# A change to a kernel

A Trainium2 kernel in raw Bass. Each change is traced through the code before it is run; then its result is given, and at the end why.

## The inputs

From the reference program:

~~~python
kernel_name = 'mk_seq_postln_d1_jaxref_r8_6734e9'
~~~

The reference program's inputs, by name, type and shape:

~~~text
L0_attn_x: float32 [8, 256, 128]
L0_attn_Wq: float32 [128, 128]
L0_attn_bq: float32 [128]
L0_attn_Wk: float32 [128, 8]
L0_attn_bk: float32 [8]
L0_attn_Wv: float32 [128, 8]
L0_attn_bv: float32 [8]
L0_attn_Wo: float32 [128, 128]
L0_attn_bo: float32 [128]
L0_ffn_g1: float32 [128]
L0_ffn_g2: float32 [128]
L0_ffn_wq: float32 [128, 1024]
L0_ffn_wk: float32 [128, 256]
L0_ffn_wv: float32 [128, 256]
L0_ffn_wo: float32 [1024, 128]
L0_ffn_router_w: float32 [128, 8]
L0_ffn_router_b: float32 [8]
L0_ffn_w1: float32 [8, 128, 256]
L0_ffn_w2: float32 [8, 128, 256]
L0_ffn_w3: float32 [8, 256, 128]
~~~

## The kernel

This version passes the check below. Parts that the changes do not touch are left out, as marked.

~~~python
from contextlib import ExitStack
import numpy as np
import concourse.bass as bass
from concourse import mybir
F32 = mybir.dt.float32
F32R = mybir.dt.float32r
BF16 = mybir.dt.bfloat16
ALU = mybir.AluOpType
ACT = mybir.ActivationFunctionType
AX = mybir.AxisListType
P = 128
NB, T, C = 8, 256, 128
NT = T // P
NTILES = NB * NT
H = 16
DA = C // H
DB = 64
HKV = 4
G = H // HKV
# ... lines 20 to 24 left out
PASSES = [(0, NB0 * NT), (NB0 * NT, NTILES)]
# ... lines 26 to 40 left out
CHUNKS = [(DIAG0, 0), (DIAG0, 1), (OFF, 0), (DIAG1, 0), (OFF, 1), (DIAG1, 1)]
KINDS_A = [DIAG0, OFF, DIAG1]
CHUNKS_A = [(kind, half) for kind in KINDS_A for half in range(2)]
NCH = len(CHUNKS)
ORDER = [("TA", "tv0"), ("TA", "tv1"), ("MA", "am0"), ("MA", "am1"), ("MB", "bm0"), ("MB", "bm1"),
         ("TA", "ot0"), ("TA", "ot1"), ("SB", "bv0"), ("MA", "am2"), ("MA", "am3"), ("TA", "ao0"), ("TA", "ao1"),
         ("MB", "bm2"), ("MB", "bm3"), ("SB", "bv1"), ("SB", "sm0"), ("MA", "am4"), ("MA", "am5"),
         ("MB", "bm4"), ("MB", "bm5"), ("SB", "bv2"), ("MA", "am6"), ("MA", "am7"), ("MA", "nm0"), ("PB", "bx"),
         ("TB", "bo0"), ("TB", "bo1"), ("MA", "am8"), ("MA", "am9"), ("MB", "bm6"), ("MB", "bm7"),
         ("PB", "p00"), ("PB", "p01"), ("PB", "p02"), ("SB", "bv3"), ("SB", "sm1"),
         ("MA", "am10"), ("MA", "am11"), ("MA", "nm1"), ("MB", "bm8"), ("MB", "bm9"),
         ("PB", "p10"), ("PB", "p11"), ("PB", "p12"), ("PA", "ax"), ("MB", "bm10"), ("MB", "bm11"), ("MB", "nmT"),
         ("PA", "qkv"), ("TB", "xfT"), ("SA", "av0"), ("PB", "r00"), ("PB", "r01"), ("PB", "r02"), ("TB", "lg"),
         ("PB", "r10"), ("PB", "r11"), ("PB", "r12"), ("SA", "av1"),
         ("PA", "qT0"), ("PA", "qT1"), ("PA", "kT0"), ("PA", "kT1")]
AHEAD = {"PA": 4, "MA": 3, "SA": 3, "TA": 2, "PB": 2, "MB": 1, "SB": 0, "TB": -1}
# ... lines 57 to 66 stand in the diff
    def __init__(self, banks):
        self.banks, self.at = banks, {}
        for step in range(FIRST, NB):
            for stage, name in ORDER:
                if stage in stages(step):
                    for at, n in IN_STEP.get(step, {}).get(name, [(step, name)]):
                        self.add(at, n)
        for n in range(NG + 1):
            for at, name in BETWEEN.get((n, 0), []) + [(NB, f"ht{n - 1}")] * (n > 0) \
                    + [(NB, f"xg{n + 1}")] * (n + 1 < NG) + [(NB, f"dn{n - 2}")] * (n > 1) + BETWEEN.get((n, 1), []):
                self.add(at, name)
        self.add(NB, f"dn{NG - 1}")
    def add(self, step, name):
        self.at[step, name] = len(self.at)
    def bank(self, step, name):
        return self.at[step, name] % self.banks
    def full(self, step, name):
        return self.at[step, name] + 1
    def freed(self, step, name):
        return self.at[step, name] // self.banks
# ... lines 87 to 105 left out
    before = np.tile(np.tri(E, k=-1, dtype=np.float32).reshape(1, -1), (P, 1))
# ... lines 107 to 126 left out
CHAIN_A, CHAIN_B = 2 * NT + 4, 2 + 4
# ... lines 128 to 137 left out
def build(nc, x, Wq, bq, Wk, bk, Wv, bv, Wo, bo, g1, g2, wq, wk, wv, wo, router_w, router_b,
          w1, w2, w3, cf, cb, out):
    with ExitStack() as ctx:
# ... lines 141 to 150 left out
        def sem(name):
            return ctx.enter_context(nc.semaphore(name))
# ... lines 153 to 165 left out
        before = cft[:, CF_BEFORE:CF_BEFORE + E * E].rearrange("p (e f) -> p e f", e=E)
# ... lines 167 to 177 left out
        wqkv = sb("wqkv", [P, (H + 2 * HKV) * DB])
        wob = sb("wob", [P, H * DB // P, C])
        g1b = sb("g1b", [P, C])
        g2b = sb("g2b", [P, C])
# ... lines 182 to 210 left out
        pvs = sb("pvs", [P, NT, 512])
# ... lines 212 to 216 left out
        pvb = [sb(f"pvb{u}", [P, HKV // 2, NT, 512]) for u in range(2)]
        smb = sb("smb", [P, NT, 512])
        flat2 = sb("flat2", [P, E * HID])
        flat0, flat1 = (b[:, :, :, :].rearrange("p a b c -> p (a b c)") for b in pvb)
# ... lines 221 to 230 left out
              flat1[:, 0:COUNT[1] * C].rearrange("p (t c) -> p t c", c=C)]
        ysb = flat_q[:, COUNT[0] * C:COUNT[0] * C + 4 * C].rearrange("p (a t c) -> p a t c", a=2, c=C)
        xgT = [xT_a, xT_b]
        flat_p = [pt[:, i].rearrange("p h t -> p (h t)") for i in range(2)]
        yg = [flat_p[i][:, 0:(hi - lo) * C].rearrange("p (t c) -> p t c", c=C) for i, (lo, hi) in enumerate(PASSES)]
        gated, hid = (flat2[:, 1024 * i:1024 * (i + 1)].rearrange("p (a t n) -> p a t n", a=2, t=2) for i in range(2))
        hidT = pvs[:, :, :].rearrange("p a (t k c) -> p a t k c", t=2, k=HK)
# ... lines 238 to 243 stand in the diff
        junk = sb("junk", [P, NT, C])
        xn = sb("xn", [P, NT, C])
        xf = sb("xf", [P, NT, C])
        xfT = sb("xfT", [P, T])
        one_row = xf[0:1, 0, :]
        class Root:
            def __init__(self, name):
                self.ss, self.v, self.ln, self.r0, self.a, self.r = (
                    sb(f"{name}_{x}", [P, NT]) for x in ("ss", "v", "ln", "r0", "a", "r"))
        root_a, root_p, root_t = Root("root_a"), Root("root_p"), Root("root_t")
# ... lines 254 to 271 left out
        fits, score = (late[:, at:at + 2 * NTILES].rearrange("p (k t) -> p k t", k=2) for at in (736, 1220))
        inv_t = sb("inv_t", [P, 512 // RG])
        wy, wx = (late[:, at:at + NTILES] for at in (768, 784))
# ... lines 275 to 300 left out
        full = sem("full")
# ... lines 302 to 309 left out
        hi_in = sem("hi_in")
        kz_in = sem("kz_in")
        chain_k = sem("chain_k")
        chain_o = sem("chain_o")
        r_dma = [sem("r_dma0"), sem("r_dma1")]
        n_dma = sem("n_dma")
        s_dma = sem("s_dma")
# ... lines 317 to 323 stand in the diff
        r0_a, r0_p, r0_t = sem("r0_a"), sem("r0_p"), sem("r0_t")
        x1_in = sem("x1_in")
        z_in = sem("z_in")
        xf_in = sem("xf_in")
        xfa_in = sem("xfa_in")
        out_dma = sem("out_dma")
        def pt_b(kind):
# ... lines 331 to 342 left out
        def filled(eng, s, name):
            eng.wait_ge(full, RING.full(s, name))
            return RING.bank(s, name)
        block = ctx.enter_context(nc.Block())
        @block.sync
        def _(sp):
# ... lines 349 to 360 left out
            for to, of in ((wqkv[:, 0:H * DB], wq), (wqkv[:, H * DB:QB], wk), (wqkv[:, QB:], wv),
                           (rw[:, :], router_w),
                           (g1b[:, :], g1[None, :].broadcast_to([P, C])),
                           (g2b[:, :], g2[None, :].broadcast_to([P, C])),
                           (wob[:, :, :], wo.rearrange("(j p) c -> p j c", p=P))):
                nc.sync.dma_start(to, of).then_inc(wb_in, 16)
# ... lines 367 to 372 left out
            def divisors(s):
# ... lines 374 to 376 left out
                for b in range(2):
                    nc.sync.dma_start(oT[DB * b:DB * (b + 1)].rearrange("p k t g c -> p (k t g c)"),
# ... lines 379 to 385 left out
            for s in range(FIRST, NB):
# ... lines 387 to 391 left out
                if "TB" in on:
# ... lines 393 to 395 left out
                if "SB" in on and s < NB - 1:
                    emptied(sp, s, "sm1")
# ... lines 398 to 407 left out
            sp.wait_ge(oT_in, 1 + NB - 1)
# ... lines 409 to 419 left out
        def _(pool):
            nc.gpsimd.memset(bias[:, :], 0.0).then_inc(prep, 1)
            nc.gpsimd.memset(ones3[:, :], 0.0).then_inc(zeroed, 1)
            nc.gpsimd.memset(oT[:, 0, 0, 0, 0:1], 0.0).then_inc(oT_in, 1)
# ... lines 424 to 429 left out
            for u in range(2):
                ins = nc.gpsimd.memset(va[u][:, :, DA:DA + 1], 1.0)
            ins.then_inc(prep, 1)
# ... lines 433 to 465 left out
            def keep_inputs(lo, hi, src):
                for k in range(lo, hi):
                    ins = nc.gpsimd.tensor_tensor(src[:, k - lo, :], src[:, k - lo, :],
                                                  wx[:, k:k + 1].broadcast_to([P, C]), ALU.mult)
                ins.then_inc(keep_in, 1)
# ... lines 471 to 473 left out
            for s in range(FIRST, NB):
                on, u, m = stages(s), s % 2, s - 1
                if "TB" in on:
                    pool.wait_ge(b_dma, 32 * s)
                    for k in range(HKV // 2):
                        ins = nc.gpsimd.tensor_tensor(
                            oT[:, k], pvb[1 - u][:, k, :, :].rearrange("p t (g c) -> p t g c", g=G), oT[:, k], ALU.mult)
                    ins.then_inc(oT_in, 1)
# ... lines 482 to 493 left out
                if "PB" in on:
                    pool.wait_ge(add_in, 6 * (s + 2) + 6)
                    if "SB" in on:
                        pool.wait_ge(full, RING.full(s, "sm1"))
                    nc.gpsimd.tensor_copy(vb[u][:, :, :, :].rearrange("p t k d -> p t (k d)"), qkr[:, :, QB:]) \
                        .then_inc(v_in, 1)
                if s == ROUTED[0]:
                    pool.wait_ge(xfa_in, NB0)
# ... lines 502 to 506 left out
                if "TB" in on:
                    pool.wait_ge(xf_in, m + 1)
                    nc.gpsimd.tensor_copy(xf_all[:, NT * m:NT * (m + 1), :], xf[:, :, :]).then_inc(xfa_in, 1)
            lo, hi = PASSES[1]
            pool.wait_ge(xfa_in, NB - 1)
            pool.wait_ge(xf_in, NB)
            scatter(1, lo, hi - NT, xf_all[:, lo:, :])
            scatter(1, hi - NT, hi, xf)
# ... lines 515 to 517 left out
            keep_inputs(hi - NT, hi, xf)
# ... lines 519 to 530 left out
        def _(pe):
            order = iter(RING.at)
# ... lines 533 to 590 left out
            def turn_values(s):
                for t in range(NT):
# ... lines 593 to 596 left out
                    for b in range(4):
                        mm = nc.tensor.transpose(o[:, P * b:P * (b + 1)], pvs[:, t, P * b:P * (b + 1)], ident)
# ... lines 599 to 645 left out
                        (qta[:, (i - 4) // 2, P:], kta[:, 2 * (i % 2):2 * (i % 2) + 2, :])
                    nc.tensor.matmul(o, q, k, start=False, stop=True, skip_group_check=True).then_inc(full, 1)
            def max_rows_a(s, t):
                if "MA" in stages(s):
                    o = fill(s, f"nm{t}")
                    emptied(pe, s, ("am3", "am11")[t])
                    nc.tensor.transpose(o[0:H, 0:P], rmax_a[:, H * t:H * (t + 1)], ident).then_inc(full, 1)
# ... lines 653 to 662 stand in the diff
                o = fill(s, "xfT")
                pe.wait_ge(xf_in, s)
                for t in range(NT):
                    mm = nc.tensor.transpose(o[:, P * t:P * (t + 1)], xf[:, t, :], ident)
                mm.then_inc(full, 1)
            def logits(s):
                o = fill(s, "lg")
                emptied(pe, s, "xfT")
                for t in range(NT):
                    nc.tensor.matmul(o[:, E * t:E * (t + 1)], xfT[:, P * t:P * (t + 1)], rw[:, :],
# ... lines 673 to 699 left out
            def wide_weights(s, qt):
                pe.wait_ge(probs_b, s * E_B + (2, NCH)[qt])
                for k in range(HKV // 2):
                    o = fill(s, f"ws{qt}{k}")
                    blocks = [DIAG0] if qt == 0 else [OFF, DIAG1]
                    for j, kind in enumerate(blocks):
                        for b in range(2):
                            hk = 2 * k + b
                            mm = nc.tensor.matmul(o[DB * b:DB * (b + 1), :], ones_f[:, 0:DB],
                                                  pt_b(kind)[:, G * hk:G * (hk + 1), :], start=j == 0,
                                                  stop=j == len(blocks) - 1, tile_position=(0, DB * b))
                    mm.then_inc(full, 1)
            def scores(s, pair):
# ... lines 713 to 716 left out
                banks = [[ps_st[:, c % 2, b, :].rearrange("p (h t) -> p h t", h=G) for b in range(2)] for c in chunks]
                for c, o in zip(chunks, banks):
                    kind, half = CHUNKS[c]
# ... lines 720 to 724 left out
                    for b in range(2):
                        hk = 2 * half + b
                        nc.tensor.matmul(o[b], top_row if kind == OFF else add_row,
                                         nrow[:, G * hk:G * (hk + 1), P * qt:P * (qt + 1)], start=True, stop=False)
                for c, o in zip(chunks, banks):
                    kind, half = CHUNKS[c]
                    kt, qt = BLOCKS[kind]
                    kk, qq = slice(P * kt, P * (kt + 1)), slice(P * qt, P * (qt + 1))
                    for kl, ql in ((False, False), (True, False), (False, True)):
                        for b in range(2):
                            rows = slice(DB * b, DB * (b + 1))
                            k = klo[u][rows, half, kk] if kl else kdiag[u][rows, half, b, kk]
                            q = (qlo if ql else qhi)[u][rows, half::2, qq]
# ... lines 738 to 756 left out
            def values(s, i):
# ... lines 758 to 763 left out
                for j, (kind, kt) in enumerate(blocks):
                    for b in range(2):
                        hk = 2 * pair + b
                        mm = nc.tensor.matmul(o[DB * b:DB * (b + 1), :], vb[s % 2][:, kt, hk, :],
                                              pt_b(kind)[:, G * hk:G * (hk + 1), :], start=j == 0,
                                              stop=j == len(blocks) - 1, tile_position=(0, DB * b))
                mm.then_inc(full, 1)
            def weights(s, qt):
# ... lines 772 to 778 left out
                for j, kind in enumerate(blocks):
                    for hk in range(HKV):
                        mm = nc.tensor.matmul(o[RG * hk:RG * (hk + 1), :], ones_f[:, 0:RG],
                                              pt_b(kind)[:, G * hk:G * (hk + 1), :], start=j == 0,
                                              stop=j == len(blocks) - 1, tile_position=(0, RG * hk))
                mm.then_inc(full, 1)
            def project(s, t):
                if t == 0:
                    emptied(pe, s, "bx")
                for i in range(3):
                    o = fill(s, f"p{t}{i}")
                    nc.tensor.matmul(o, xT_b[:, P * t:P * (t + 1)], wqkv[:, 512 * i:512 * (i + 1)],
# ... lines 791 to 799 left out
            def step(s):
# ... lines 801 to 834 left out
                scores(s, 1)
                maxima_a(s, 4, 6)
                maxima(s, 4, 6)
                values(s, 2)
                maxima_a(s, 6, 8)
                max_rows_a(s, 0)
                scores(s, 2)
# ... lines 842 to 848 stand in the diff
                if "PB" in on:
                    project(s, 0)
                if s == NB - 1:
                    turn_slots(0, *GROUPS[0])
# ... lines 853 to 858 stand in the diff
                maxima_a(s, 10, 12)
                max_rows_a(s, 1)
                maxima(s, 8, 10)
                if "PB" in on:
                    project(s, 1)
                if "PA" in on:
                    n = s + AHEAD["PA"]
# ... lines 866 to 873 left out
                if "TB" in on and s < NB - 1:
# ... lines 875 to 882 left out
                if "TB" in on and s < NB - 1:
# ... lines 884 to 899 left out
            def find_experts(n):
                tiles = [tile for _, g in GROUPS[n:n + 2] for tile in g]
                if tiles:
                    pe.wait_ge(map_in, GROUPS[min(n + 1, NG - 1)][0] + 1)
                    _, at = nc.values_load_multi_w_load_instructions(
                        tmap[0:1, tiles[0]:tiles[-1] + 1], engines=[mybir.EngineType.PE],
                        min_val=0, max_val=(E - 1) * HID)
                    expert.update(zip(tiles, at))
# ... lines 908 to 924 left out
            def down(n, g):
                emptied(pe, NB, f"ht{n}")
                o = fill(NB, f"dn{n}")
                for t, tile in enumerate(g):
                    at = expert.pop(tile)
                    for k in range(HK):
                        mm = nc.tensor.matmul(o[:, C * t:C * (t + 1)], hidT[:, n % 2, t, k, :],
                                              w3_flat[:, bass.ds(at + C * k, C)], start=k == 0, stop=k == HK - 1)
                mm.then_inc(full, 1)
            def between(n, half):
                for at, name in BETWEEN.get((n, half), []):
                    if name == "cnt1":
# ... lines 937 to 944 stand in the diff
                        logits(at)
            pe.wait_ge(w12_in, 32)
            pe.wait_ge(w3_in, 16)
            pe.wait_ge(probs_b, NB * E_B)
            for n, (i, g) in enumerate(GROUPS):
                up(n, i, g)
# ... lines 951 to 964 left out
        def _(dve):
            def newton(root, chain, at):
                nc.vector.tensor_tensor(root.a[:, :], root.r0[:, :], root.r0[:, :], ALU.mult).then_inc(chain, 1)
                dve.wait_ge(chain, at + 1)
                nc.vector.tensor_tensor(root.a[:, :], root.a[:, :], root.v[:, :], ALU.mult).then_inc(chain, 1)
                dve.wait_ge(chain, at + 2)
                nc.vector.tensor_scalar(root.a[:, :], root.a[:, :], -0.5, 1.5, ALU.mult, ALU.add).then_inc(chain, 1)
                dve.wait_ge(chain, at + 3)
                nc.vector.tensor_tensor(root.r[:, :], root.r0[:, :], root.a[:, :], ALU.mult).then_inc(chain, 1)
                dve.wait_ge(chain, at + 4)
            def mean_square(src, root, chain, at, var):
                for t in range(NT):
                    nc.vector.tensor_tensor_reduce(junk[:, t, :], src[:, t, :], src[:, t, :], 1.0, 0.0, ALU.mult,
                                                   ALU.add, root.ss[:, t:t + 1]).then_inc(chain, 1)
                dve.wait_ge(chain, at + 2)
                nc.vector.tensor_scalar(root.v[:, :], root.ss[:, :], 1.0 / C, EPS_RMS, ALU.mult, ALU.add) \
                    .then_inc(var, 1)
# ... lines 982 to 995 left out
            def reduce_rows(s, name, lo, hi, heads_of):
                for i in range(lo, hi):
                    b = filled(dve, s, f"{name}{i}")
# ... lines 999 to 1012 left out
            def rotate_a(s):
                n = s + AHEAD["PA"]
                b = filled(dve, s, "qkv")
# ... lines 1016 to 1023 left out
                half = DA // 2
                nc.vector.tensor_tensor(heads(m1, 0, DA), heads(src, 0, DA), tab(0, 0, DA), ALU.mult)
                nc.vector.tensor_tensor(heads(m2, 0, half), heads(src, half, DA), tab(1, 0, half), ALU.mult)
                nc.vector.tensor_tensor(heads(m2, half, DA), heads(src, 0, half), tab(1, half, DA), ALU.mult) \
# ... lines 1028 to 1033 left out
            def normalise_a(s):
                m = s + AHEAD["TA"]
                for t in range(NT):
                    b = filled(dve, s, f"tv{t}")
# ... lines 1038 to 1040 left out
                    nc.vector.tensor_tensor(oa_tok[:, t, :, :], o[:, :, 0:DA],
                                            rda[:, t, :].unsqueeze(2).broadcast_to([P, H, DA]),
                                            ALU.mult).then_inc(free[b], 1)
            def residual_a(s):
# ... lines 1045 to 1049 left out
                for t in range(NT):
                    b = filled(dve, s, f"ao{t}")
# ... lines 1052 to 1062 left out
            def layernorm_a(s):
                m = s + AHEAD["TA"]
                dve.wait_ge(r0_a, m + 1)
                newton(root_a, chain_a, CHAIN_A * m + 2 * NT)
                for t in range(NT):
                    ins = nc.vector.tensor_scalar(x1_all[:, NT * m + t, :], y_a[:, t, :], mv[:, t, 0:1],
                                                  root_a.r[:, t:t + 1], ALU.subtract, ALU.mult)
                ins.then_inc(x1_in, 1)
                dve.wait_ge(x1_in, m + 1)
            def rotate(s, t):
                n = s + AHEAD["PB"]
                for i in range(3):
                    b = filled(dve, s, f"p{t}{i}")
                    at = 6 * n + (3 * t + i)
                    if at > 1:
                        dve.wait_ge(add_in, at - 1)
                    if at % 6 == 0 and n:
                        dve.wait_ge(v_in, n)
                    w, nh = (512, 8) if i < 2 else (HKV * DB, HKV)
                    half = DB // 2
# ... lines 1083 to 1089 left out
                    nc.vector.tensor_tensor(heads(qkr[:, t, 512 * i:512 * i + w], 0, DB), heads(src, 0, DB),
                                            tab(0, 0, DB), ALU.mult)
                    nc.vector.tensor_tensor(heads(m2, 0, half), heads(src, half, DB), tab(1, 0, half), ALU.mult)
                    nc.vector.tensor_tensor(heads(m2, half, DB), heads(src, 0, half), tab(1, half, DB),
                                            ALU.mult).then_inc(free[b], 1)
            def split(s, t):
                u, n = s % 2, s + AHEAD["PB"]
                for i in range(3):
# ... lines 1098 to 1101 left out
                    if i < 2:
                        ins = nc.vector.tensor_tensor(qlo[u][:, 4 * i:4 * i + 4, cols], src,
                                                      qhi[u][:, 4 * i:4 * i + 4, cols].bitcast(F32), ALU.subtract)
                    else:
                        for k in range(2):
                            half = slice(DB * k, DB * (k + 1))
                            ins = nc.vector.tensor_tensor(klo[u][half, :, cols], src[half, 0:2],
                                                          kdiag[u][half, :, k, cols].bitcast(F32), ALU.subtract)
                    ins.then_inc(free[b], 1)
# ... lines 1111 to 1113 left out
            def step(s):
# ... lines 1115 to 1118 left out
                if "TB" in on:
                    invert(s)
                if "TA" in on:
                    normalise_a(s)
                maxima_a(s, 0, 2)
                maxima(s, 0, 2)
                if s == ROUTED[0]:
                    first_choices(0)
# ... lines 1127 to 1132 stand in the diff
                maxima(s, 2, 4)
                if "TA" in on:
                    layernorm_a(s)
                if s == ROUTED[0]:
                    slots(0)
                    shares(*PASSES[0], 1)
                if "PB" in on:
                    x1 = x1_all[:, NT * n:NT * (n + 1), :]
                    mean_square(x1, root_p, chain_p, CHAIN_B * n, var_p)
                maxima_a(s, 4, 6)
                maxima(s, 4, 6)
                if "PB" in on:
                    dve.wait_ge(r0_p, n + 1)
                    newton(root_p, chain_p, CHAIN_B * n + 2)
                    for t in range(NT):
                        ins = nc.vector.scalar_tensor_tensor(xn[:, t, :], x1[:, t, :], root_p.r[:, t:t + 1],
# ... lines 1149 to 1154 stand in the diff
                maxima_a(s, 8, 10)
                maxima(s, 6, 8)
                if "PB" in on:
                    rotate(s, 0)
                maxima_a(s, 10, 12)
                if "TB" in on:
                    dve.wait_ge(r0_t, m + 1)
                    newton(root_t, chain_t, CHAIN_B * m + 2)
                    if m:
                        dve.wait_ge(xfa_in, m)
                    for t in range(NT):
                        ins = nc.vector.scalar_tensor_tensor(xf[:, t, :], y[:, t, :], root_t.r[:, t:t + 1],
                                                             g2b[:, :], ALU.mult, ALU.mult)
                    ins.then_inc(xf_in, 1)
                maxima(s, 8, 10)
                if "PB" in on:
                    rotate(s, 1)
                maxima(s, 10, 12)
                if "PA" in on:
# ... lines 1174 to 1182 stand in the diff
                    split(s, 1)
            at = [0]
            def link(ins):
                at[0] += 1
                ins.then_inc(chain_r, 1)
                dve.wait_ge(chain_r, at[0])
            TT, V = nc.vector.tensor_tensor, nc.vector
            def invert_weights(s, t):
                turned = vb[0][:, :, :, :].rearrange("p t k d -> p (t k d)")
                for k in range(HKV // 2):
                    b = filled(dve, s, f"ws{t}{k}")
                    V.transpose(turned, ps_r[:, b, :]).then_inc(free[b], 1)
                    emptied(dve, s, f"ws{t}{k}")
                    link(V.reciprocal(inv_t[:, :], turned.rearrange("p (j r) -> p j r", r=RG)[:, :, 0]))
# ... lines 1197 to 1212 stand in the diff
                    TT(y[:, t, :], ps_r[:, b, 0:C], x1_all[:, NT * m + t, :], ALU.add).then_inc(free[b], 1)
                for t in range(NT):
                    emptied(dve, s, f"bo{t}")
                TT(z_all[:, NT * m:NT * (m + 1), :], x1_all[:, NT * m:NT * (m + 1), :], y[:, :, :], ALU.add) \
                    .then_inc(z_in, 1)
            def take_logits(s, m):
                b = filled(dve, s, "lg")
                V.tensor_copy(lg_all[:, NT * m:NT * (m + 1), :],
                              ps_r[:, b, 0:NT * E].rearrange("p (t e) -> p t e", t=NT)).then_inc(free[b], 1)
            def first_choices(part):
# ... lines 1223 to 1225 left out
                emptied(dve, (NB0, NB)[part], "lg")
                src = lg_all[:, here, :]
                for k in range(2):
                    link(V.tensor_reduce(top[:, k, here], src, AX.X, ALU.max))
                    link(TT(rt[:, 0, here], src, top[:, k, here].unsqueeze(2).broadcast_to([P, n, E]), ALU.is_equal))
                    link(TT(rt[:, 0, here], rt[:, 0, here], down.unsqueeze(1).broadcast_to([P, n, E]), ALU.mult))
                    link(V.tensor_reduce(ru[:, 0, here], rt[:, 0, here], AX.X, ALU.max))
                    link(TT(oh[:, k, here], rt[:, 0, here], ru[:, 0, here].unsqueeze(2).broadcast_to([P, n, E]),
                            ALU.is_equal))
                    if k == 0:
                        link(V.scalar_tensor_tensor(rt[:, 1, here], oh[:, 0, here], -3e38, lg_all[:, here, :],
                                                    ALU.mult, ALU.add))
                        src = rt[:, 1, here]
                link(V.tensor_copy(oh_b[:, :, here, :], oh[:, :, here, :]))
                TT(ru[:, 1, here], top[:, 1, here], top[:, 0, here], ALU.subtract).then_inc(oh_in, 1)
            def admit(part):
# ... lines 1242 to 1245 left out
                b = filled(dve, s, f"cnt{part}")
                V.tensor_copy(rt[:, :, here], counted(part)).then_inc(free[b], 1)
                emptied(dve, s, f"cnt{part}")
                link(TT(rv[:, here], rt[:, 0, here], rt[:, 1, here], ALU.add))
                for k, seen in enumerate((rt[:, 0, here], rv[:, here])):
                    link(V.scalar_tensor_tensor(oh[:, k, here], seen, float(CAP), oh[:, k, here], ALU.is_lt, ALU.mult))
                for k in range(2):
                    link(TT(rt[:, k, here], oh[:, k, here], iota.unsqueeze(1).broadcast_to([P, n, E]), ALU.mult))
                link(TT(rv[:, here], rt[:, 0, here], rt[:, 1, here], ALU.max))
                link(V.tensor_reduce(slot[:, 0, here], rv[:, here], AX.X, ALU.max))
                TT(chosen[:, here], iota.unsqueeze(1).broadcast_to([P, n, E]),
                   slot[:, 0, here].unsqueeze(2).broadcast_to([P, n, E]), ALU.is_equal).then_inc(ch_in, 1)
            def shares(lo, hi, count):
                here = slice(lo, hi)
                dve.wait_ge(e_in, count)
                link(V.tensor_scalar(ru[:, 3, here], ru[:, 2, here], 1.0, None, ALU.add))
                link(V.reciprocal(score[:, 0, here], ru[:, 3, here]))
                link(TT(score[:, 1, here], ru[:, 2, here], score[:, 0, here], ALU.mult))
                link(V.tensor_reduce(fits[:, :, here], oh[:, :, here], AX.X, ALU.add))
                link(TT(fits[:, :, here], fits[:, :, here], score[:, :, here], ALU.mult))
                link(TT(score[:, :, here], score[:, :, here], fits[:, :, here], ALU.subtract))
                link(TT(wy[:, here], fits[:, 0, here], fits[:, 1, here], ALU.add))
                TT(wx[:, here], score[:, 0, here], score[:, 1, here], ALU.add).then_inc(share_in, 1)
            def slots(i):
# ... lines 1270 to 1273 left out
                b = filled(dve, ROUTED[i], f"rk{i}")
                total = ranked(i)[:, n, :]
                link(TT(over[:, :, :], total.unsqueeze(2).broadcast_to([P, E, 4]),
                        full_tiles.unsqueeze(1).broadcast_to([P, E, 4]), ALU.is_gt))
                link(V.tensor_reduce(held, over[:, :, :], AX.X, ALU.add))
                link(TT(pref[:, :, :], held.unsqueeze(1).broadcast_to([P, E, E]), before, ALU.mult))
                link(V.tensor_reduce(first, pref[:, :, :], AX.X, ALU.add))
                link(V.tensor_scalar(last, first, float(P), float(P * START[i]), ALU.mult, ALU.add))
                TT(rt[:, 0, here], ranked(i)[:, 0:n, :], last.unsqueeze(1).broadcast_to([P, n, E]), ALU.add) \
                    .then_inc(free[b], 1)
                emptied(dve, ROUTED[i], f"rk{i}")
                link(TT(rt[:, 0, here], rt[:, 0, here], chosen[:, here], ALU.mult))
                link(V.tensor_reduce(slot[:, 0, here], rt[:, 0, here], AX.X, ALU.max))
                link(V.scalar_tensor_tensor(slot[:, 1, here], slot[:, 0, here], 0.0, spare[:, here], ALU.is_equal, ALU.mult))
                V.scalar_tensor_tensor(sidx[:, here], slot[:, 0, here], -1.0, slot[:, 1, here], ALU.add, ALU.add) \
                    .then_inc(sc_in, 1)
                link(TT(last, first, held, ALU.add))
                e3 = ended[:, 0:count * E].rearrange("p (t e) -> p t e", e=E)
                link(TT(e3, places[:, 0:count].unsqueeze(2).broadcast_to([P, count, E]),
                        last.unsqueeze(1).broadcast_to([P, count, E]), ALU.is_ge))
                link(V.tensor_reduce(ahead[:, 0:count], e3, AX.X, ALU.add))
                V.tensor_scalar(tmap[:, START[i]:START[i] + count], ahead[:, 0:count], float(E - 1), float(HID),
                                ALU.min, ALU.mult).then_inc(map_in, 1)
                dve.wait_ge(sc_in, i + 1)
                link(V.tensor_scalar(slot[:, 1, here], slot[:, 0, here], 0.0, float(P * sum(COUNT[:i + 1]) + 1),
                                     ALU.is_equal, ALU.mult))
                link(V.scalar_tensor_tensor(gidx[:, here], slot[:, 0, here], float(-1 - P * START[i]), slot[:, 1, here], ALU.add, ALU.add))
            for s in range(FIRST, NB):
                step(s)
            def newton_root(v, a, r):
                I32 = mybir.dt.int32
                link(V.tensor_scalar(a.bitcast(I32), v.bitcast(I32), 1, None, ALU.logical_shift_right))
                link(V.tensor_scalar(r.bitcast(I32), a.bitcast(I32), -1, 0x5f3759df, ALU.mult, ALU.add))
                link(V.tensor_scalar(v, v, -0.5, None, ALU.mult))
                for _ in range(3):
                    link(TT(a, r, r, ALU.mult))
                    link(TT(a, a, v, ALU.mult))
                    link(V.scalar_tensor_tensor(r, a, 1.5, r, ALU.add, ALU.mult))
            def gate(n, g):
# ... lines 1313 to 1316 left out
                TT(gated[:, n % 2, 0:t, :], asb[:, n % 2, 0:t, :], ps_st[:, n % 2, 0:t, HID:], ALU.mult) \
                    .then_inc(prod_e, 1)
            def take_hidden(n, g):
                b = filled(dve, NB, f"ht{n}")
                w = len(g) * HID
                V.tensor_copy(hidT[:, n % 2].rearrange("p t k c -> p (t k c)")[:, 0:w], ps_r[:, b, 0:w]) \
                    .then_inc(free[b], 1)
            def take_outputs(n, g):
                b = filled(dve, NB, f"dn{n}")
                if n > 1:
                    dve.wait_ge(ys_dma[n % 2], 16 * (n // 2))
                V.tensor_copy(ysb[:, n % 2, 0:len(g), :], ps_r[:, b, 0:len(g) * C].rearrange("p (t c) -> p t c", c=C)) \
                    .then_inc(free[b], 1)
            def add_kept(lo, hi, count):
                dve.wait_ge(keep_in, count)
                for k in range(lo, hi):
                    kept = xf[:, k - (NTILES - NT), :] if k >= NTILES - NT else xf_all[:, k, :]
                    ins = TT(z_all[:, k, :], z_all[:, k, :], kept, ALU.add)
                link(ins)
            def add_outputs(part):
# ... lines 1337 to 1343 left out
                for k in range(lo, hi):
                    ins = V.scalar_tensor_tensor(z_all[:, k, :], yg[i][:, k - PASSES[i][0], :], wy[:, k:k + 1],
                                                 z_all[:, k, :], ALU.mult, ALU.add)
                link(ins)
                for k in range(lo, hi):
                    ins = V.bn_stats(fstat[:, k, :], z_all[:, k, :])
                link(ins)
            def layernorm(lo, hi, parts):
                for i in range(lo, hi):
                    ins = V.bn_aggr(fmv[:, i, :], fstat[:, i, :])
                link(ins)
                fv, fa, fr = (froot[:, x, lo:hi] for x in range(3))
                link(V.tensor_scalar(fv, fmv[:, lo:hi, 1], EPS_LN, None, ALU.add))
                newton_root(fv, fa, fr)
                for first, end in parts:
                    for i in range(first, end):
                        ins = V.tensor_scalar(z_all[:, i, :], z_all[:, i, :], fmv[:, i, 0:1], froot[:, 2, i:i + 1],
                                              ALU.subtract, ALU.mult)
# ... lines 1362 to 1384 stand in the diff
                if (n, half) == (10, 1):
                    dve.wait_ge(z_in, NB)
                    add_kept(0, 5, 1)
                if (n, half) == (11, 1):
                    add_kept(5, 10, 1)
                if (n, half) == (12, 1):
                    add_kept(10, 16, 3)
                if (n, half) == (14, 1):
# ... lines 1393 to 1399 stand in the diff
                if n > 0:
                    take_hidden(n - 1, GROUPS[n - 1][1])
                if n > 1:
                    take_outputs(n - 2, GROUPS[n - 2][1])
                between(n, 1)
            take_hidden(NG - 1, GROUPS[NG - 1][1])
            take_outputs(NG - 2, GROUPS[NG - 2][1])
# ... lines 1407 to 1412 left out
        def _(act):
# ... lines 1414 to 1422 left out
            def exp_a(s, c):
                n = s + AHEAD["SA"]
                kind, half = CHUNKS_A[c]
                act.wait_ge(sc_a, n * E_A + c + 1)
                nc.scalar.activation(pt_a(kind)[:, 8 * half:8 * half + 8, :],
                                     ps_st[:, c % 2, :, :].rearrange("p b (h t) -> p (b h) t", h=4),
                                     ACT.Exp, scale=DA ** -0.5).then_inc(probs_a, 1)
            def exp(s, c):
                if "SB" in stages(s):
                    kind, half = CHUNKS[c]
                    act.wait_ge(sc_b, s * E_B + c + 1)
                    nc.scalar.activation(pt_b(kind)[:, 8 * half:8 * half + 8, :],
                                         ps_st[:, c % 2, :, :].rearrange("p b (h t) -> p (b h) t", h=4),
                                         ACT.Exp, scale=DB ** -0.5).then_inc(probs_b, 1)
            def neg_max(s):
                b = filled(act, s, "nmT")
# ... lines 1439 to 1442 left out
            def turned_x(s, name, xT):
                b = filled(act, s, name)
                nc.scalar.activation(xT[:, :], ps_r[:, b, 0:T], ACT.Copy).then_inc(free[b], 1)
            def inverse_root(root, var, ln, r0, count):
                act.wait_ge(var, count)
                nc.scalar.activation(root.ln[:, :], root.v[:, :], ACT.Ln).then_inc(ln, 1)
                act.wait_ge(ln, count)
                nc.scalar.activation(root.r0[:, :], root.ln[:, :], ACT.Exp, scale=-0.5).then_inc(r0, 1)
            def turned_a(s, name, to):
                for t in range(NT):
                    b = filled(act, s, f"{name}{t}")
                    nc.scalar.activation(to[:, :, P * t:P * (t + 1)], ps_r[:, b, :].rearrange("p (b t) -> p b t", b=4),
                                         ACT.Copy).then_inc(free[b], 1)
            def neg_max_a(s, t):
                if "MA" in stages(s):
                    n = s + AHEAD["MA"]
                    b = filled(act, s, f"nm{t}")
# ... lines 1460 to 1462 left out
            def take_values_a(s, qt):
                b = filled(act, s, f"av{qt}")
                nc.scalar.activation(pvs[:, qt, :], ps_r[:, b, :], ACT.Copy).then_inc(free[b], 1)
            def take_turned(s):
                for t in range(NT):
                    b = filled(act, s, f"ot{t}")
                    nc.scalar.activation(oTa[:, P * t:P * (t + 1)], ps_r[:, b, 0:P], ACT.Copy).then_inc(free[b], 1)
            def take_values(s, i):
                if "SB" in stages(s):
                    b = filled(act, s, f"bv{i}")
                    if i == 0 and s > 1:
                        act.wait_ge(oT_in, 1 + s - 1)
                    nc.scalar.activation(pvb[s % 2][:, i % 2, i // 2, :], ps_r[:, b, :], ACT.Copy).then_inc(free[b], 1)
            def take_weights(s, qt):
                if "SB" in stages(s) and s < NB - 1:
                    b = filled(act, s, f"sm{qt}")
# ... lines 1479 to 1481 left out
            def high_parts(s, t):
                u = s % 2
                for i in range(3):
                    b = filled(act, s, f"r{t}{i}")
                    src = ps_r[:, b, :].rearrange("p (j t) -> p j t", j=4)
                    cols = slice(P * t, P * (t + 1))
                    if i < 2:
                        ins = nc.scalar.activation(qhi[u][:, 4 * i:4 * i + 4, cols], src, ACT.Copy)
                    else:
                        for k in range(2):
                            half = slice(DB * k, DB * (k + 1))
                            ins = nc.scalar.activation(kdiag[u][half, :, k, cols], src[half, 0:2], ACT.Copy)
                    ins.then_inc(hi_in, 1)
            def turned_tokens(s):
                b = filled(act, s, "xfT")
                nc.scalar.activation(xfT[:, :], ps_r[:, b, 0:T], ACT.Copy).then_inc(free[b], 1)
            def step(s):
# ... lines 1499 to 1510 left out
                if "TA" in on:
                    inverse_root(root_a, var_a, ln_a, r0_a, s + AHEAD["TA"] + 1)
# ... lines 1513 to 1515 left out
                exp(s, 3)
                if "PB" in on:
                    inverse_root(root_p, var_p, ln_p, r0_p, n + 1)
                take_values(s, 2)
                neg_max_a(s, 0)
                exp(s, 4)
# ... lines 1522 to 1532 stand in the diff
                    turned_x(s, "ax", xT_a)
                if "SA" in on:
                    exp_a(s, 0)
                    exp_a(s, 1)
                if "MB" in on:
                    neg_max(s)
                if "TB" in on and s < NB - 1:
                    turned_tokens(s)
# ... lines 1541 to 1559 left out
            def take_slots(n, g):
                b = filled(act, NB, f"xg{n}")
# ... lines 1562 to 1570 left out
                nc.scalar.activation(asb[:, n % 2, 0:t, :], ps_st[:, n % 2, 0:t, 0:HID], ACT.Copy).then_inc(a_in, 1)
            def gelu(n, g):
                act.wait_ge(prod_e, n + 1)
                if n > 1:
                    filled(act, NB, f"ht{n - 2}")
                t = len(g)
                nc.scalar.activation(hid[:, n % 2, 0:t, :], gated[:, n % 2, 0:t, :], ACT.Gelu).then_inc(hid_in, 1)
# ... lines 1578 to 1590 stand in the diff
                    nc.scalar.preload_act_table_set("gelu_and_others")
_NAMES = ["L0_attn_x", "L0_attn_Wq", "L0_attn_bq", "L0_attn_Wk", "L0_attn_bk", "L0_attn_Wv", "L0_attn_bv",
          "L0_attn_Wo", "L0_attn_bo", "L0_ffn_g1", "L0_ffn_g2", "L0_ffn_wq", "L0_ffn_wk", "L0_ffn_wv",
          "L0_ffn_wo", "L0_ffn_router_w", "L0_ffn_router_b", "L0_ffn_w1", "L0_ffn_w2", "L0_ffn_w3"]
def kernel(**inputs):
    import concourse.bacc as bacc
    from concourse.bass_utils import run_bass_kernel_spmd
# ... lines 1598 to 1608 left out
~~~

## The check

Each version is built for the chip and then run in the instruction-level simulator with its race detector on. The run must end, and the outputs must be finite and agree with the reference within bounds. A version can fail by a data race, a semaphore race, a deadlock, NaN or inf, wrong values, a read of memory that it has not written, or a refusal by the build. The simulator fills memory that was never written with NaN and refuses most reads of bytes that still belong to an earlier tile.

## Change 1, to the kernel above

~~~diff
--- before.py
+++ after.py
@@ -57,10 +57,11 @@
 FIRST = -AHEAD["PA"]
 ROUTED = [NB - 2, NB]
 IN_STEP = {NB - 2: {"bv0": [(NB - 2, "bv0"), (NB - 2, "cnt0")], "sm0": [(NB - 2, "sm0"), (NB - 2, "rk0")]},
-           NB - 1: {"sm0": [(NB - 1, "ws00"), (NB - 1, "ws01")], "bv3": [], "xfT": [], "lg": [],
-                    "sm1": [(NB, "xg0"), (NB - 1, "ws10"), (NB - 1, "ws11"), (NB - 1, "bv3")]}}
-BETWEEN = {(0, 0): [(NB - 1, "xfT")], (0, 1): [(NB, "bo0"), (NB, "bo1")], (1, 0): [(NB - 1, "lg")],
-           (2, 0): [(NB, "xfT")], (3, 0): [(NB, "lg")], (4, 0): [(NB, "cnt1")], (5, 0): [(NB, "rk1")]}
+           NB - 1: {"sm0": [(NB - 1, "ws00"), (NB - 1, "ws01")], "bv3": [], "bo0": [], "bo1": [], "xfT": [], "lg": [],
+                    "sm1": [(NB, "xg0"), (NB - 1, "ws10"), (NB - 1, "ws11"), (NB - 1, "bv3"),
+                            (NB - 1, "bo0"), (NB - 1, "bo1"), (NB, "bo0"), (NB, "bo1")]}}
+BETWEEN = {(0, 0): [(NB - 1, "xfT")], (0, 1): [(NB - 1, "lg")], (1, 0): [(NB, "xfT")], (1, 1): [(NB, "lg")],
+           (2, 1): [(NB, "cnt1")], (3, 1): [(NB, "rk1")]}
 def stages(step):
     return {x for x, a in AHEAD.items() if 0 <= step + a < NB}
 class Ring:
@@ -238,6 +239,9 @@
         asb = prod[:, :, :].rearrange("p a (t n) -> p a t n", t=2)
         sums = sb("sums", [2 * H, P])
         oT = sb("oT", [P, HKV // 2, NT, G, P])
+        flat_w = wqkv[:, :]
+        oT_last = [[x.rearrange("p (g c) -> p g c", g=G) for x in y]
+                   for y in ((flat_w[:, 0:512], flat_w[:, 512:1024]), (flat_w[:, 1024:1536], pvs[:, 1, :]))]
         y = sb("y", [P, NT, C])
         stat = sb("stat", [P, NT, 6])
         mv = sb("mv", [P, NT, 2])
@@ -317,7 +321,7 @@
         i_dma = sem("i_dma")
         b_dma = sem("b_dma")
         inv_in = sem("inv_in")
-        oT_in = sem("oT_in")
+        oT_in, last_in = sem("oT_in"), sem("last_in")
         chain_a, chain_p, chain_t = sem("chain_a"), sem("chain_p"), sem("chain_t")
         var_a, var_p, var_t = sem("var_a"), sem("var_p"), sem("var_t")
         ln_a, ln_p, ln_t = sem("ln_a"), sem("ln_p"), sem("ln_t")
@@ -653,10 +657,13 @@
             def project_out(s):
                 for t in range(NT):
                     o = fill(s, f"bo{t}")
-                    if t == 0:
+                    if t == 0 and s < NB:
                         pe.wait_ge(oT_in, 1 + s)
+                    if t == 0 and s == NB:
+                        pe.wait_ge(last_in, 1)
                     for j in range(H // 2):
-                        mm = nc.tensor.matmul(o[:, 0:C], oT[:, j % 2, t, j // 2, :], wob[:, j, :],
+                        of = oT[:, j % 2, t, j // 2, :] if s < NB else oT_last[j % 2][t][:, j // 2, :]
+                        mm = nc.tensor.matmul(o[:, 0:C], of, wob[:, j, :],
                                               start=j == 0, stop=j == H // 2 - 1)
                     mm.then_inc(full, 1)
             def turn_tokens(s):
@@ -842,7 +849,7 @@
                 if "PB" in on:
                     pe.wait_ge(xn_in, s + AHEAD["PB"] + 1)
                     turn_x(s, "bx", xn)
-                if "TB" in on:
+                if "TB" in on and s < NB - 1:
                     project_out(s)
                 maxima_a(s, 8, 10)
                 maxima(s, 6, 8)
@@ -853,6 +860,8 @@
                     find_experts(0)
                     weights(s, 1)
                     values(s, 3)
+                    project_out(s)
+                    project_out(NB)
                 else:
                     values(s, 3)
                     weights(s, 1)
@@ -937,8 +946,6 @@
                         counts(1)
                     if name == "rk1":
                         ranks(1)
-                    if name == "bo0":
-                        project_out(at)
                     if name == "xfT":
                         turn_tokens(at)
                     if name == "lg":
@@ -1127,6 +1134,7 @@
                     admit(0)
                 if s == NB - 1:
                     invert_weights(s, 0)
+                    divide_values(s, 0)
                 maxima_a(s, 2, 4)
                 if "TA" in on:
                     residual_a(s)
@@ -1149,6 +1157,9 @@
                                                              g1b[:, :], ALU.mult, ALU.mult)
                     ins.then_inc(xn_in, 1)
                 maxima_a(s, 6, 8)
+                if s == NB - 1:
+                    invert_weights(s, 1)
+                    divide_values(s, 1)
                 if "TB" in on:
                     residual(s, m)
                     mean_square(y, root_t, chain_t, CHAIN_B * m, var_t)
@@ -1174,9 +1185,6 @@
                     rotate_a(s)
                 if "PB" in on:
                     split(s, 0)
-                if s == NB - 1:
-                    divide_values(s, 0)
-                    invert_weights(s, 1)
                 if "TB" in on and s < NB - 1:
                     take_logits(s, m)
                 if "PB" in on:
@@ -1197,16 +1205,14 @@
                     link(V.transpose(smb[:, k, :].rearrange("p (j r) -> p j r", r=RG),
                                      inv_t[:, :].unsqueeze(2).broadcast_to([P, 512 // RG, RG])))
             def divide_values(s, t):
-                if t == 0:
-                    filled(dve, s, "bo1")
                 emptied(dve, s, ("bv1", "bv3")[t])
                 for k in range(HKV // 2):
-                    ins = TT(oT[:, k, t], pvb[s % 2][:, k, t, :].rearrange("p (g c) -> p g c", g=G),
+                    ins = TT(oT_last[k][t], pvb[s % 2][:, k, t, :].rearrange("p (g c) -> p g c", g=G),
                              smb[:, k, :].rearrange("p (g c) -> p g c", g=G), ALU.mult)
                 if t == 0:
                     link(ins)
                 else:
-                    ins.then_inc(oT_in, 1)
+                    ins.then_inc(last_in, 1)
             def residual(s, m):
                 for t in range(NT):
                     b = filled(dve, s, f"bo{t}")
@@ -1362,23 +1368,13 @@
                     ins.then_inc(fin_in, 1)
             def between(n, half):
                 if (n, half) == (0, 1):
-                    residual(NB, NB - 1)
-                    mean_square(y, root_t, chain_t, CHAIN_B * (NB - 1), var_t)
-                if (n, half) == (1, 0):
                     take_logits(NB - 1, NB - 2)
-                    dve.wait_ge(var_t, NB)
-                    newton_root(root_t.v[:, :], root_t.a[:, :], root_t.r[:, :])
-                    dve.wait_ge(xfa_in, NB - 1)
-                    for t in range(NT):
-                        ins = V.scalar_tensor_tensor(xf[:, t, :], y[:, t, :], root_t.r[:, t:t + 1], g2b[:, :],
-                                                     ALU.mult, ALU.mult)
-                    ins.then_inc(xf_in, 1)
-                if (n, half) == (3, 0):
+                if (n, half) == (1, 1):
                     take_logits(NB, NB - 1)
                     first_choices(1)
-                if (n, half) == (4, 0):
+                if (n, half) == (2, 1):
                     admit(1)
-                if (n, half) == (5, 0):
+                if (n, half) == (3, 1):
                     slots(1)
                 if (n, half) == (8, 1):
                     shares(*PASSES[1], 2)
@@ -1393,7 +1389,16 @@
                     add_outputs(0)
                 if (n, half) == (15, 1):
                     add_outputs(1)
-            divide_values(NB - 1, 1)
+            dve.wait_ge(xf_in, NB - 1)
+            residual(NB, NB - 1)
+            mean_square(y, root_t, chain_t, CHAIN_B * (NB - 1), var_t)
+            dve.wait_ge(r0_t, NB)
+            newton(root_t, chain_t, CHAIN_B * (NB - 1) + 2)
+            dve.wait_ge(xfa_in, NB - 1)
+            filled(dve, NB - 1, "xfT")
+            for t in range(NT):
+                ins = V.scalar_tensor_tensor(xf[:, t, :], y[:, t, :], root_t.r[:, t:t + 1], g2b[:, :], ALU.mult, ALU.mult)
+            ins.then_inc(xf_in, 1)
             for n, (i, g) in enumerate(GROUPS):
                 gate(n, g)
                 between(n, 0)
@@ -1522,11 +1527,14 @@
                 if "PB" in on:
                     turned_x(s, "bx", xT_b)
                 exp(s, 5)
-                if "TB" in on:
+                if "TB" in on and s < NB - 1:
                     inverse_root(root_t, var_t, ln_t, r0_t, m + 1)
                 if s == NB - 1:
                     take_slots(0, GROUPS[0][1])
                 take_values(s, 3)
+                if s == NB - 1:
+                    inverse_root(root_t, var_t, ln_t, r0_t, NB - 1)
+                    inverse_root(root_t, var_t, ln_t, r0_t, NB)
                 take_weights(s, 1)
                 neg_max_a(s, 1)
                 if "PA" in on:
@@ -1578,13 +1586,11 @@
             nc.scalar.preload_act_table_set("gelu_and_others")
             for n, (i, g) in enumerate(GROUPS):
                 copy(n, g)
-                if n == 0:
-                    turned_tokens(NB - 1)
+                if n < 2:
+                    turned_tokens(NB - 1 + n)
                 if n + 1 < NG:
                     take_slots(n + 1, GROUPS[n + 1][1])
                 gelu(n, g)
-                if n == 1:
-                    turned_tokens(NB)
                 if n == 7:
                     nc.scalar.preload_act_table_set("natural_log_exp_and_others")
                     weigh(*PASSES[1], 2)
~~~

### Trace

1. The hunks in order.
- Ring: in step NB-1=7, "bo0" and "bo1" move from their ORDER place to the end of the "sm1" list. (8,bo0) and (8,bo1) leave BETWEEN and follow them. (8,xfT), lg, cnt1 and rk1 shift to earlier half-slots.
- Buffers: `flat_w` views wqkv [128,1536]. `oT_last` is three 512-column slices of it plus `pvs[:, 1, :]`.
- Semaphore: `last_in`.
- PE: project_out(8) waits `last_in` and reads `oT_last`. Step 7 calls project_out(7) and project_out(8) after values(7,3).
- PE between: the bo0 branch goes.
- DVE: divide_values(7,0) and (7,1) move up into step 7. The residual for NB moves before the group loop. The root uses newton with r0_t.
- ACT: inverse_root counts 7 and 8 come after take_values(7,3). turned_tokens(NB) moves to n==1 before take_slots.

2. Ring order against PE issue. In step 7, `on` holds stages with 0 <= 7+a < 8: SB (0) and TB (-1). MB (1) gives 8, so it is out. PB, PA, MA, SA and TA are out.
ORDER filtered to SB and TB: bv0, bv1, sm0, bv2, bo0, bo1, bv3, sm1, xfT, lg. After IN_STEP this is bv0, bv1, ws00, ws01, bv2, then xg0, ws10, ws11, bv3, bo0(7), bo1(7), bo0(8), bo1(8).
PE in step 7: scores and values to values(7,2), `if "TB" in on and s < NB - 1` skips the old project_out, turn_slots(0) fills xg0, find_experts(0), weights(7,1) gives ws10 and ws11, values(7,3) gives bv3, then project_out(7) and project_out(8). This agrees entry by entry. `"bo0": []` removes the old entries, and sm1's list names them.

3. BETWEEN against the other consumers. The ring per n is: BETWEEN(n,0), ht(n-1), xg(n+1), dn(n-2), BETWEEN(n,1). n=0 gives xg1, then (7,lg). Before xg1 stands (7,xfT).
DVE: between(0,1) takes lg(7). ACT: n=0 runs turned_tokens(7) and then take_slots(1), matching xfT(7), xg1.
n=1: (8,xfT), ht0, xg2, then (8,lg). ACT at n=1 runs turned_tokens(8), then take_slots(2). DVE between(1,1) runs take_logits(NB).
n=2: half 1 holds cnt1, and DVE (2,1) runs admit(1). n=3: rk1, and DVE (3,1) runs slots(1). All agree.

4. DVE order in step 7. The lines run invert(7) under TB, maxima returning empty, then invert_weights(7,0), divide_values(7,0). Later come invert_weights(7,1), divide_values(7,1), residual(7,6), mean_square, then newton on r0_t with m+1=7, xf for m=6, and `xf_in`. Here m is s-1=6, so NT*m is tiles 12 and 13.
PE needs for bo0(7): `oT_in >= 8`. oT_in starts at 1 from the memset and Pool adds one per TB step. TB is on for s=1..7, seven increments, so 8 after step 7. The waits `1 + s` = 8 fit. Formerly DVE supplied the ninth; it is now `last_in`, reached after divide_values(7,1).

5. Does DVE deadlock before residual? invert_weights(7,1) needs ws10 full. PE reaches ws10 after xg0 and after probs_b 7*6+6, which needs exp(7,5). ACT runs exp(5), inverse_root skipped at s=7, take_slots(0), take_values(3). take_slots(0) needs xg0, which PE fills before ws10.
divide_values(7,1) waits emptied bv3, needing take_values(7,3), next on ACT. PE frees follow: bo0(7) needs oT_in, bo0(8) needs last_in, which DVE posts before residual(7). Banks: if the ring has 4, bo1(8) requires bv3's slot freed; 2 banks would require bo0(7) freed by residual(7), which DVE runs after divide_values(7,1). No cycle either way.

6. ACT then runs inverse_root with var_t 7, then 8. var_t 7 comes from mean_square in step 7. The call passes count 7: `ln` count 7, r0 count 7. DVE newton waits `r0_t, m+1` = 7. The second call waits var_t 8, from the tail mean_square; r0_t 8 releases newton. DVE waits r0_t 7 inside step 7 and ACT reaches that without needing more of DVE: take_values(7,3) is already done. Does anything on ACT in step 7 sit between these calls and need DVE later? take_weights is skipped at s=7, neg_max_a skipped.
ACT waits for var_t 8, which needs bo0(8), bo1(8) filled, then residual. PE supplies these without ACT. No cycle.

7. Root buffer hazards. mean_square(NB) writes root_t.ss and root_t.v. v was read by ACT's Ln of count 7; DVE passed r0_t>=7, issued after ln_t 7, so ordered. newton(7) finished with dve.wait_ge(chain, at+4). chain counts: CHAIN_B=6; residual(8) uses at=6*7=42, and m=6 used 36..42. newton takes at+2..+6. Consistent. Is root_t.v visible to newton? It follows r0_t 8, which follows var_t 8.
root_t.r's old readers: the step-7 xf writes; `dve.wait_ge(xf_in, NB - 1)` orders them, since step 7's xf_in is the seventh increment. y is rewritten by residual(NB), after that same wait.

8. x1_all and z_in. residual(NB, 7) adds to z_all tiles 14,15 and its z_in is the eighth. between(10,1) waits NB. residual's own read of `emptied bo{t}` is unchanged. mean_square(y) reads y after emptied bo waits, so y is complete.

9. xf overwritten for tiles 14,15. Readers of the older xf: Pool copy at step 7 increments xfa_in to 7; DVE waits `xfa_in, NB - 1`=7. PE transposes xfT(7): `filled(dve, NB - 1, "xfT")` waits full. PE reaches xfT(7) in between(0,0) after `probs_b`, w12_in, w3_in and up(0). Is up(0) dependent on DVE gate? up(0) needs xg0 taken (ACT take_slots(0), done) and ps_st free. DVE has not run gate(0), and need not.
Does xfT(7) need a free bank held by DVE's later work? Prior entries bo0(8), bo1(8) are freed by residual(NB), which DVE runs before the filled wait. Correct: no cycle. Does between(0,0) precede anything needing gate(0)? The order by ring is xfT first.

10. Pool: does xf_in 8 block earlier work? Pool needs xfa 7 and xf_in 8, both reachable. Scatter for pass 1 waits sc_in, posted in (3,1).

11. oT_last memory. wqkv's last reader is project for PB, s+2 <= 7, so last at step 5; also any PA use is left out. `wqkv` for stage B only. DVE writing at step 7 must follow PE's step-5 reads: DVE has consumed p12 of step 5 in rotate, a full-count wait on that matmul, and a later ring wait covers it. Does anything in the tail alias wqkv? Seen aliases include flat2, pvb, pt, late, xT; whether lines left out load expert weights into wqkv is unseen.
The matmul dtype: wqkv was declared without dtype like pvs and wob, so the same as oT, presumably fp32; oT's declaration has the same default. The slices g=4, c=128: 512 columns. `[:, j // 2, :]` with j//2 0..3 is valid.

12. pvs[:,1,:] is oT_last[1][1]. hidT is all of pvs: `hidT` p a=2 with t,k,c; a = n%2, so pvs[:,1] is hidT for odd n. take_hidden(1) comes at n=2 on DVE. Its PE reader is project_out(8), finished before residual(NB) passed `filled bo1(8)`. Safe. Earlier readers: av and turn_values transposes at TA, last step 5, seen full via tv1.

13. smb: divide_values(7,0) reads smb, `link(ins)` waits completion, then invert_weights(7,1) rewrites it. Good. But smb previously held the divisor rows from s=6: written by take_weights (ACT), read by SP DMA. invert_weights(7,0) already stood at the same early place in step 7 and wrote smb there.
inv_t and `turned`=vb[0]: values(6) reads vb[0]; values(7) reads vb[1]. The (7,1) call overwrites vb[0] again after link waits.

14. pvb: divide_values(7,0) reads pvb[1] after emptied bv1; the bv0 copy precedes it on ACT and free of another bank; emptied bv1 follows in-order ACT but bv0's own completion is through an earlier instruction on the strict FIFO engine. The same wait stood before, and `emptied` on "bv1" with k covering i%2 = 0,1 is: k=0 from bv0, k=1 from bv1. ACT instructions finish in order, the Trainium skill calling that queue strict FIFO. The bv2/bv3 pair likewise.
With t=0 moved up: needs ws01 and bv1 full. PE's order puts both before scores(7,1); ACT take_values(7,1) precedes too. The removed `filled(dve, s, "bo1")` protected oT against project_out(7), not needed now that another buffer is written.

15. The early writes: does Pool's oT for step 7 use pvb[1-u]=pvb[0]? That is disjoint from pvb[1]. flat0/flat1 alias pvb: xg gather targets in flat1 (`flat1[:, 0:COUNT[1]*C]`) are for pass 1, loaded after scatter 1, after xf_in 8, hence after last_in. flat0 holds w3, whose load is unseen but unchanged.

16. root_t's earlier tail used newton_root on DVE instead of ACT; ACT now does Ln and Exp at step 7 under the exp table set, before the gelu preload. Tables are in "natural_log_exp_and_others". Values remain within accuracy used for other tiles.

17. PE psum: up(0) uses ps_st banks, project_out ps_r. emptied frees: bo DVE frees in residual. free[b] is per bank with a mixed engine; counts come from ring position, one per entry. Entry totals are unchanged at each name.
take_logits(7) at (0,1): lg(7) needs xfT(7) emptied by ACT turned_tokens(7), which follows copy(0), which needs up(0). DVE gate(0) needs a_in and up(0). ht0 is at n=1, after gelu(0). No cycle. lg(8) at (1,1) follows xfT(8) with xf_in 8. ACT turned_tokens(8) writes xfT, whose reader lg(7) PE has issued; xfT(8) is filled after lg(7) on in-order PE, so ACT's `filled` covers it.

18. first_choices(1) at (1,1) waits emptied lg(8). cnt1 at (2,1) follows oh_in. shares (8,1) uses e_in, from ACT weigh at n==7, unchanged. rt scratch is all on DVE. The scatter for pass 1 comes earlier than before.

19. Weighing: orders and counts close. The riskiest new access is oT_last over wqkv and pvs[:,1], closed for pvs by residual(NB)'s `filled` on bo1 before take_hidden. What remains is an unprinted alias or wait. The forecast is a pass.

Verdict before the run: it passes the check (chance of passing: 77 in 100).

### Result

The version passed the check. It also gave the right result on a Trainium2 chip.

## Why change 1 passed

A near version failed with a data race:

~~~text
RaceCondition: Single-core race (core 0)
WRITE(y) without proper synchronization with prior op READ(y) which is DVE instruction #879, but this WRITE is only synchronized with DVE instructions through #878.
Prior Instruction I-6253 : DVE TensorScalarPtr wait:S[xfa_in]>=6 out=[dt.float32@xf_set:[[256, 128], [1, 128]]] in=[dt.float32@y_set:[[256, 128], [1, 128]], dt.float32@root_t_r_set:[[2, 128], [1, 1]], dt.float32@g2b_set:[[128, 128], [1, 128]]] op0=AluOpType.mult reverse0=False op1=AluOpType.mult reverse1=False apply_transpose=False is_tensor_scalar_addr=False is_scalar_tensor_tensor=True is_tensor_tensor_scan=False negate_second_output=False 
[cut]
~~~

From that version to this one:

~~~diff
--- before.py
+++ after.py
@@ -1390,4 +1390,5 @@
                 if (n, half) == (15, 1):
                     add_outputs(1)
+            dve.wait_ge(xf_in, NB - 1)
             residual(NB, NB - 1)
             mean_square(y, root_t, chain_t, CHAIN_B * (NB - 1), var_t)
~~~

The easiest place to break was `y`. In step 7 DVE reads `y` in the two operations that make `xf` for tiles 12 and 13. `residual(NB, NB - 1)` then writes `y` again on the same engine, with little between.

Before the change several things ordered them. DVE ran `divide_values(7, 0)` and `invert_weights(7, 1)` after the `xf` operations of step 7, and the `link` waits in them cover earlier DVE instructions; the change moves both calls ahead of those operations. There was also a chain through PE. `turn_tokens(7)` waits `xf_in`, and PE ran it before `project_out(8)`, whose `bo0` the residual waits for with `filled`. The new ring puts (8, `bo0`) ahead of (7, `xfT`), so that `filled` no longer implies that the `xf` operations are done. The waits `xfa_in, NB - 1` and `filled(dve, NB - 1, "xfT")` come only after the write.

`dve.wait_ge(xf_in, NB - 1)` restores the order, because step 7 makes the seventh increment.

The near version lacks only that line. Its message names a WRITE(y) against READ(y), DVE instruction #879, with `wait:S[xfa_in]>=6`. That fits the first `xf` operation of step 7, m = 6. The writer is cut, and is likely the `y` write in `residual`.

The deciding rule comes from the message: DVE program order alone does not satisfy the race detector for a write after a read. The Trainium skill's VectorE page measures the same-engine hazard only for a read after a write, and no chip run of the near version is shown.

The trace in hindsight. The forecast was right. Step 7 decided it: it closes the rewrite of `y` with `dve.wait_ge(xf_in, NB - 1)` and the seventh increment, though step 19 names another access as the riskiest.

Step 1 is false in "`divide_values(7,0)` and `(7,1)` move up into step 7": (7,0) already stood in step 7, and only (7,1) enters it. Step 7 is false in "residual(8) uses at=6*7=42": that argument goes to `mean_square`. Step 5 is false in its two-bank case: there `bo1(8)` would reuse the slot of `bo1(7)`, not `bo0(7)`. Step 12 is false in calling av a reader of `pvs`: `take_values_a` writes it.

Steps 5 (`E_B`, bank count), 10 (the scatter's wait), 11 (dtype, other uses of `wqkv`), 15 (the waits on `flat0`) and 16 (table set) rested on left-out lines or a guess. The result settles the doubt about an unseen alias of `wqkv` for this run.

To carry over. When a fill on another engine is moved ahead of an operation whose wait used to carry an order, check each buffer that the consumer rewrites, such as `y` here, for an earlier read on its own engine that only that chain, or a same-engine wait moved by the same change, covered.
